# A change to a kernel

A Trainium2 kernel in raw Bass. Each change is traced through the code before it is run; then its result is given, and at the end why.

## The inputs

From the reference program:

~~~python
kernel_name = 'mk_macaron_d1_jaxref_r8_b28879'
_drawn_inputs = setup_inputs
def setup_inputs(seed: int=0):
    np.random.seed(seed)
    _w = jnp.asarray
    def _L0_attn_setup():
        import jax, jax.numpy as jnp
        import numpy as np
        D_MODEL = 256
        D_HEAD = 128
        N_HEADS = 16
        D_LATENT = 64
        B = 2
        S = 256
        key = jax.random.key(seed)
        ks = jax.random.split(key, 6)
        sc = 0.02
        return {'x': jax.random.normal(ks[0], (B, S, D_MODEL), jnp.float32), 'W_down': jax.random.normal(ks[1], (D_LATENT, D_MODEL), jnp.float32) * sc, 'W_uk': jax.random.normal(ks[2], (N_HEADS * D_HEAD, D_LATENT), jnp.float32) * sc, 'W_uv': jax.random.normal(ks[3], (N_HEADS * D_HEAD, D_LATENT), jnp.float32) * sc, 'W_q': jax.random.normal(ks[4], (N_HEADS * D_HEAD, D_MODEL), jnp.float32) * sc, 'W_o': jax.random.normal(ks[5], (D_MODEL, N_HEADS * D_HEAD), jnp.float32) * sc}
    _L0_attn_in = _L0_attn_setup()
    def _L0_ffn_setup():
        import jax, jax.numpy as jnp
        import numpy as np
        import math
        NUM_EXPERTS = 12
        TOP_K = 2
        CAP_FACTOR = 1.25
        key = jax.random.key(seed)
        k0, k1, k2, k3, k4 = jax.random.split(key, 5)
        B, S, H, F = (4, 512, 256, 32)
        hidden_states = jax.random.normal(k0, (B, S, H), jnp.float32)
        gate_w = jax.random.normal(k1, (NUM_EXPERTS, H), jnp.float32) * 0.02
        w1 = jax.random.normal(k2, (NUM_EXPERTS, F, H), jnp.float32) * 0.02
        w2 = jax.random.normal(k3, (NUM_EXPERTS, H, F), jnp.float32) * 0.02
        w3 = jax.random.normal(k4, (NUM_EXPERTS, F, H), jnp.float32) * 0.02
        return dict(hidden_states=hidden_states, gate_w=gate_w, w1=w1, w2=w2, w3=w3)
    _L0_ffn_in = _L0_ffn_setup()
    _d = {'L0_attn_x': _L0_attn_in['x'], 'L0_attn_W_down': _L0_attn_in['W_down'], 'L0_attn_W_uk': _L0_attn_in['W_uk'], 'L0_attn_W_uv': _L0_attn_in['W_uv'], 'L0_attn_W_q': _L0_attn_in['W_q'], 'L0_attn_W_o': _L0_attn_in['W_o'], 'L0_ffn_gate_w': _L0_ffn_in['gate_w'], 'L0_ffn_w1': _L0_ffn_in['w1'], 'L0_ffn_w2': _L0_ffn_in['w2'], 'L0_ffn_w3': _L0_ffn_in['w3']}
    _x0 = _d['L0_attn_x']
    _d['L0_attn_x'] = jax.random.normal(jax.random.fold_in(jax.random.key(seed), 1), (2, 512, 256), dtype=_x0.dtype)
    del _x0
    return _d
def setup_inputs(seed=0):
    import zlib
    import numpy as np
    out = dict(_drawn_inputs(seed))
    spreads = {}
    factors = {'L0_attn_W_down': 7.206,
     'L0_attn_W_uk': 8.0,
     'L0_attn_W_uv': 6.324,
     'L0_attn_W_q': 8.0,
     'L0_attn_W_o': 6.436,
     'L0_ffn_gate_w': 8.0,
     'L0_ffn_w1': 8.0,
     'L0_ffn_w2': 8.0,
     'L0_ffn_w3': 8.0}
    for name, (base, spread) in spreads.items():
        noise = np.random.default_rng([zlib.crc32(name.encode()), seed]).standard_normal(out[name].shape)
        drawn = base * np.exp(spread * noise) if base else spread * noise
        out[name] = jnp.asarray(drawn.astype(out[name].dtype))
    for name, factor in factors.items():
        out[name] = (out[name] * factor).astype(out[name].dtype)
    return out
~~~

## The kernel

This version passes the check below. Parts that the changes do not touch are left out, as marked.

~~~python
import concourse.bass as bass
from concourse import mybir
from contextlib import ExitStack
def bass_macaron_moe_mla_moe(
    nc: bass.Bass,
    x_in: bass.AP,
    W_down: bass.AP,
    W_uk: bass.AP,
    W_uv: bass.AP,
    W_q: bass.AP,
    W_o: bass.AP,
    gate_w: bass.AP,
    w1: bass.AP,
    w2: bass.AP,
    w3: bass.AP,
    out: bass.AP,
):
    F32 = mybir.dt.float32
    BF16 = mybir.dt.bfloat16
    FP16 = mybir.dt.float16
    I32 = mybir.dt.int32
    ALU = mybir.AluOpType
    ACT = mybir.ActivationFunctionType
    AX = mybir.AxisListType
    P = 128
    B, SEQ, D = x_in.shape
    T = B * SEQ
    NB = T // P
    SB = SEQ // P
    DC = D // P
    HALF = T // 2
    HB = HALF // P
    E, F, _ = w1.shape
    EF = E * F
    FC = EF // P
    EPC = P // F
    CAP = -(-T * 5 // (E * 4))
    LAT = W_down.shape[0]
    H = W_uk.shape[0] // P
    NP = H // 2
    SCALE = 1.0 / float(P) ** 0.5
    EPS = 1e-5
    HUGE = 1.5e38
    HEAD_UNITS = [[(0, 2, 0), (0, 0, 3 * P)], [(0, 3, 0)], [(0, 1, 0), (1, 1, 2 * P)],
                  [(1, 2, 0), (1, 0, 3 * P)], [(1, 3, 0)]]
    HU = len(HEAD_UNITS)
    UNITS = 2 * HU
    SEQ_DONE = {2: 0, 4: 1}
    SCORE_BANK = [0, 1, 2, 0, 1, 2, 0, 1, 2, 1]
    HELD_BY = [-4, -1, -2, 0, 1, 2, 3, 4, 5, 7]
    x_d = x_in.rearrange("b s d -> (b s) d").rearrange("(n p) d -> p n d", p=P)
    out_d = out.rearrange("b s d -> (b s) d").rearrange("(n p) d -> p n d", p=P)
    ctx = ExitStack()
    with ctx:
        def sb(name, shape, dt):
            return ctx.enter_context(nc.sbuf_tensor(name, shape, dt))
        def sem(name):
            return ctx.enter_context(nc.semaphore(name))
# ... lines 59 to 61 left out
        onesb = sb("onesb", [P, P], BF16)
# ... lines 63 to 66 left out
        X = sb("X", [P, NB, D], F32)
        xn = sb("xn", [P, NB, D], F32)
        xT = sb("xT", [P, DC, T], F32)
        xT_hi = sb("xT_hi", [P, DC, T], FP16)
# ... lines 71 to 99 left out
        w3n = sb("w3n", [P, FC, D], F32)
# ... lines 101 to 103 left out
        gateT = sb("gateT", [P, DC, E], F32)
# ... lines 105 to 127 left out
        nmax = sb("nmax", [P, UNITS, 2], F32)
        rsum = sb("rsum", [P, B, SB], F32)
        cst = sb("cst", [P, B, SB, LAT], F32)
        bank = [ctx.enter_context(nc.psum_tensor(f"bank{i}", [P, 512], F32)) for i in range(8)]
        ld = {n: sem(f"ld_{n}") for n in ("x0", "x1", "gate", "w1", "w3", "w2", "wd", "wq", "wuk", "wuv", "wo")}
        consts = sem("consts")
        const_step = sem("const_step")
        var_ready = [sem(f"var_ready{i}") for i in range(3)]
        std_ready = [sem(f"std_ready{i}") for i in range(3)]
        xn_ready = [sem(f"xn_ready{i}") for i in range(3)]
        xT_ps = [sem(f"xT_ps{i}") for i in range(3)]
        xT_32 = [sem(f"xT_32_{i}") for i in range(2)]
        xThi_ready = [sem(f"xThi_ready{i}") for i in range(3)]
        xTlo_ready = [sem(f"xTlo_ready{i}") for i in range(3)]
        lg_ps = [sem(f"lg_ps{i}") for i in range(2)]
# ... lines 143 to 150 left out
        z_ready = [sem(f"z_ready{i}") for i in range(2)]
# ... lines 152 to 156 left out
        hTlo_dve = [sem(f"hTlo_dve{i}") for i in range(2)]
        y_ps = [sem(f"y_ps{i}") for i in range(2)]
        x_added = [sem(f"x_added{i}") for i in range(3)]
        w_ps = sem("w_ps")
        w_hi = sem("w_hi")
        w_lo = sem("w_lo")
        m_ps = sem("m_ps")
        m_hi = sem("m_hi")
        m_lo = sem("m_lo")
        woT_ps = sem("woT_ps")
        woT_ready = sem("woT_ready")
        n_ps = sem("n_ps")
        n_hi = sem("n_hi")
# ... lines 170 to 197 left out
        def weight_splits():
            for n, wT in enumerate((w1T, w3T)):
                for c in range(DC):
                    yield bank[2 * n + c][:, 0:EF], [t[:, c, :] for t in wT]
            yield bank[4][:, 0:2 * D], [t[:, 0:2, :].rearrange("p j d -> p (j d)") for t in w2T]
            yield bank[5][:, 0:D], [t[:, 2, :] for t in w2T]
            src = bank[5][:, D:D + DC * LAT].rearrange("p (c l) -> p c l", c=DC)
            yield src.unsqueeze(2).to_broadcast([P, DC, 2, LAT]), [t[:, :, :, :] for t in wdT]
        N_W = 2 * DC + 3
        GATE_AT = D + DC * LAT
        def tokens(t):
            return slice(t * HALF, (t + 1) * HALF)
        def blk(n):
            return slice(n * P, (n + 1) * P)
        def beyond(i, j):
            return isinstance(i, int) and i * UNITS + j >= NP * UNITS
        @block.sync
        def _(sp):
            sp.dma_start(X[:, 0:HB, :], x_d[:, 0:HB, :]).then_inc(ld["x0"], 16)
            sp.dma_start(X[:, HB:NB, :], x_d[:, HB:NB, :]).then_inc(ld["x1"], 16)
            sp.dma_start(gaten[:, :], gate_w).then_inc(ld["gate"], 16)
            for c in range(DC):
                sp.dma_start(w2n[:, c, :].rearrange("p (e f) -> p e f", e=E),
                             w2[:, blk(c), :].rearrange("e p f -> p e f")).then_inc(ld["w2"], 16)
            sp.dma_start(wdn[:, :], W_down).then_inc(ld["wd"], 16)
            sp.dma_start(wq, W_q.rearrange("(h p) d -> p h d", p=P)).then_inc(ld["wq"], 16)
            sp.dma_start(wuk[:, :, :], W_uk.rearrange("(h p) l -> p h l", p=P)).then_inc(ld["wuk"], 16)
            sp.dma_start(wo, W_o.rearrange("(c p) n -> p c n", p=P)).then_inc(ld["wo"], 16)
            sp.dma_start(wuv[:, :, :], W_uv.rearrange("(h p) l -> p h l", p=P)).then_inc(ld["wuv"], 16)
            sp.wait_ge(woT_ready, 8)
            with sp.Fori(0, NP) as i:
                for t in range(2):
                    sp.wait_ge(u_lo, i * 2 + (t + 1))
                    for side in range(2):
                        for part in range(2):
                            sp.dma_start(uc[LAT * part:LAT * (part + 1), bass.ds(i * 2 + side, 1), tokens(t)],
                                         stage[LAT * side:LAT * (side + 1), 0, part:part + 1, tokens(t)]).then_inc(u_moved[t], 16)
            for n in range(NB):
                sp.wait_ge(x_added[2], n + 1)
                sp.dma_start(out_d[:, n, :], X[:, n, :]).then_inc(stored, 16)
            sp.wait_ge(stored, 16 * NB)
        @block.gpsimd
        def _(pool):
            nc.gpsimd.memset(ident[:, :], 0.0)
            nc.gpsimd.memset(tri[:, :], 1.0)
            nc.gpsimd.memset(onesb[:, :], 1.0)
            nc.gpsimd.memset(maskneg[:, :], 0.0)
            nc.gpsimd.memset(sel[:, :, :], 0.0)
            nc.gpsimd.memset(lat[:, :, LAT:LAT + 1], 1.0)
            nc.gpsimd.iota(rank_i[:, :, :], pattern=[[0, NB], [-1, E]], base=E, channel_multiplier=0).then_inc(const_step, 1)
            pool.wait_ge(const_step, 1)
            nc.gpsimd.affine_select(out=ident[:, :], in_=ident[:, :], compare_op=ALU.not_equal, fill=1.0,
                                    base=0, pattern=[[-1, P]], channel_multiplier=1)
            nc.gpsimd.affine_select(out=tri[:, :], in_=tri[:, :], compare_op=ALU.is_ge, fill=0.0,
                                    base=0, pattern=[[1, P]], channel_multiplier=-1)
            nc.gpsimd.affine_select(out=maskneg[:, :], in_=maskneg[:, :], compare_op=ALU.is_ge, fill=-1e30,
                                    base=0, pattern=[[-1, P]], channel_multiplier=1)
            nc.gpsimd.tensor_copy(rank[:, :, :], rank_i[:, :, :])
            nc.gpsimd.affine_select(out=sel[:, :, :], in_=sel[:, :, :], compare_op=ALU.not_equal, fill=1.0,
                                    base=0, pattern=[[EPC, FC], [1, EPC], [0, F]], channel_multiplier=-1).then_inc(const_step, 1)
            pool.wait_ge(const_step, 2)
            nc.gpsimd.tensor_copy(identb[:, :], ident[:, :])
            nc.gpsimd.affine_select(out=sel[:, :, :], in_=sel[:, :, :], compare_op=ALU.not_equal, fill=1.0,
                                    base=E, pattern=[[EPC, FC], [1, EPC], [0, F]], channel_multiplier=-1).then_inc(consts, 1)
            def ffn(L):
                k = 0
                for t in range(2):
                    for c in range(DC):
                        k += 1
                        pool.wait_ge(xThi_ready[2 * L], k)
                        nc.gpsimd.tensor_tensor(xT_lo[:, c, tokens(t)], xT[:, c, tokens(t)], xT_hi[:, c, tokens(t)],
                                                ALU.subtract).then_inc(xTlo_ready[2 * L], 1)
                for s in range(0, 2 * FC, 2):
                    t, j = divmod(s, FC)
                    pool.wait_ge(hThi_ready[L], s + 1)
                    nc.gpsimd.tensor_tensor(hT_lo[:, j, tokens(t)], g[:, j, tokens(t)], hT_hi[:, j, tokens(t)],
                                            ALU.subtract).then_inc(hTlo_pool[L], 1)
            ffn(0)
            pool.wait_ge(n_hi, 4)
            with pool.Fori(0, H - 1) as h:
                for b in range(B):
                    pool.wait_ge(ctx_free, h * B + (B + b + 1))
                    nc.gpsimd.tensor_copy(c_hi[:, SB * b:SB * (b + 1), bass.ts(h, LAT)], cst[:, b, :, :]).then_inc(chi_ready, 1)
                    pool.wait_ge(chi_ready, h * B + (b + 1))
                    nc.gpsimd.tensor_tensor(c_lo[:, SB * b:SB * (b + 1), bass.ts(h, LAT)], cst[:, b, :, :],
                                            c_hi[:, SB * b:SB * (b + 1), bass.ts(h, LAT)], ALU.subtract).then_inc(clo_ready, 1)
            ffn(1)
        @block.scalar
        def _(act):
            act.dma_start(w1n[:, :, :], w1.rearrange("e f d -> (e f) d").rearrange("(j p) d -> p j d", p=P)).then_inc(ld["w1"], 16)
            act.dma_start(w3n[:, :, :], w3.rearrange("e f d -> (e f) d").rearrange("(j p) d -> p j d", p=P)).then_inc(ld["w3"], 16)
            def layernorm_std(i, t):
                act.wait_ge(var_ready[i], t + 1)
                half = slice(t * HB, (t + 1) * HB)
                nc.scalar.activation(std[:, half], ve[:, half], ACT.Sqrt).then_inc(std_ready[i], 1)
            def split_xT(L, t):
                for c in range(DC):
                    act.wait_ge(xT_32[L], DC * t + c + 1)
                    nc.scalar.copy(xT_hi[:, c, tokens(t)], xT[:, c, tokens(t)]).then_inc(xThi_ready[2 * L], 1)
            def ffn(L):
                def copy_h1(s):
                    act.wait_ge(h_ps[L], s + 1)
                    if s >= 2:
                        act.wait_ge(z_ready[L], s - 1)
                    nc.scalar.copy(h1c[:, s % 2, :], bank[2 * (s % 2)][:, :]).then_inc(h1_ready[L], 1)
                def silu(s):
                    t, j = divmod(s, FC)
                    act.wait_ge(z_ready[L], s + 1)
                    nc.scalar.activation(g[:, j, tokens(t)], g[:, j, tokens(t)], ACT.Silu).then_inc(silu_ready[L], 1)
                def split_h(s):
                    t, j = divmod(s, FC)
                    act.wait_ge(hw_ready[L], s + 1)
                    nc.scalar.copy(hT_hi[:, j, tokens(t)], g[:, j, tokens(t)]).then_inc(hThi_ready[L], 1)
                copy_h1(0)
                copy_h1(1)
                split_xT(L, 1)
                silu(0)
                silu(1)
                act.wait_ge(dlt_ready[L], 1)
                nc.scalar.activation(e2[:, :], dlt[:, :], ACT.Exp).then_inc(e2_ready[L], 1)
                for s in range(2, 2 * FC - 1):
                    copy_h1(s)
                    if s > 2:
                        silu(s - 1)
                split_h(0)
                copy_h1(5)
                silu(4)
                split_h(1)
                silu(5)
                for s in range(2, 2 * FC):
                    split_h(s)
            layernorm_std(0, 0)
            for k, (src, dst) in enumerate(weight_splits()):
                act.wait_ge(w_ps, N_W if k >= N_W - 2 else k + 1)
                nc.scalar.copy(dst[0], src).then_inc(w_hi, 1)
                if k == 2 * DC - 1:
                    split_xT(0, 0)
                    layernorm_std(0, 1)
            ffn(0)
            for k in range(4):
                act.wait_ge(m_ps, k + 1)
                c, hg = divmod(k, 2)
                nc.scalar.activation(Mq[0][:, c, 8 * hg:8 * hg + 8, :].rearrange("p h l -> p (h l)"), bank[4 + k][:, :],
                                     ACT.Copy, scale=SCALE).then_inc(m_hi, 1)
            layernorm_std(1, 0)
            layernorm_std(1, 1)
            for k in range(8):
                act.wait_ge(woT_ps, k + 1)
                nc.scalar.copy(woT[:, 2 * k:2 * k + 2, :].rearrange("p h d -> p (h d)"), bank[k % 4][:, :]).then_inc(woT_ready, 1)
            for k in range(2 * DC):
                t, c = divmod(k, DC)
                act.wait_ge(xT_ps[1], k + 1)
                nc.scalar.copy(xT_hi[:, c, tokens(t)], bank[k][:, :]).then_inc(xThi_ready[1], 1)
            def split_queries(i, t):
                if not isinstance(i, int):
                    act.wait_ge(u_moved[t], i * 64)
                act.wait_ge(u_ps, i * 2 + (t + 1))
                nc.scalar.copy(stage[:, 0, 0, tokens(t)], bank[7][:, :]).then_inc(u_hi, 1)
            def exponent(i, j):
                u = j % UNITS
                act.wait_ge(max_ready, i * UNITS + (j + 1))
                for n, (b, q, at) in enumerate(HEAD_UNITS[u % HU]):
                    cols = slice(at, at + P * (q + 1))
                    last = nc.scalar.activation(prob[:, u % 2, cols], bank[SCORE_BANK[u]][:, cols], ACT.Exp,
                                                bias=nmax[:, u, n:n + 1])
                last.then_inc(prob_ready, 1)
            def split(i, j):
                act.wait_ge(pT_ps, i * UNITS + (j + 1))
                nc.scalar.copy(pT_hi[:, j % 2, :], bank[3 + j % 2][:, :]).then_inc(pThi_ready, 1)
            def attention_step(i, j, queries=True):
                if not beyond(i, j + 3):
                    exponent(i, j + 3)
                if queries and j in (1, 3):
                    split_queries(i + 1, j // 2)
                if not beyond(i, j + 2):
                    split(i, j + 2)
            split_queries(0, 0)
            for t in range(2):
                act.wait_ge(lat_ps, t + 1)
                nc.scalar.copy(latT_hi[:, tokens(t)], bank[4 + t][:, :]).then_inc(lat_hi, 1)
            act.wait_ge(lat_ps, 3)
            nc.scalar.copy(lat[:, :, 0:LAT], bank[6][:, :].rearrange("p (n l) -> p n l", n=NB)).then_inc(lat_hi, 1)
            split_queries(0, 1)
            for k in range(4):
                act.wait_ge(n_ps, k + 1)
                nc.scalar.copy(Nv[0][:, 2 * k:2 * k + 2, :].rearrange("p h d -> p (h d)"), bank[k][:, :]).then_inc(n_hi, 1)
            exponent(0, 0)
            exponent(0, 1)
# ... lines 386 to 392 left out
            for j in range(1, UNITS):
                attention_step(NP - 1, j, queries=False)
                if j in (UNITS - 2, UNITS - 1):
                    b = j - (UNITS - 2)
                    act.wait_ge(ctx_free, (H - 1) * B + B + b + 1)
                    nc.scalar.copy(c_hi[:, SB * b:SB * (b + 1), (H - 1) * LAT:H * LAT], cst[:, b, :, :]).then_inc(chi_last, 1)
            def context_hi(r, waited):
                act.wait_ge(cT_ps, waited)
                nc.scalar.copy(stage[:, r, 0, :], bank[2 * r][:, :].bitcast(BF16)).then_inc(cThi_ready, 1)
            context_hi(0, 1)
            with act.Fori(0, NB // 2 - 1) as i:
# ... lines 404 to 411 left out
        def _(dve):
            steps = [0]
            def link(ins):
                steps[0] += 1
                ins.then_inc(dve_step, 1)
                dve.wait_ge(dve_step, steps[0])
            def variances(i, t):
                half = range(HB * t, HB * (t + 1))
                if i == 0:
                    dve.wait_ge(ld[f"x{t}"], 16)
                for n in half:
                    last = nc.vector.bn_stats(st[:, n, :], X[:, n, :])
                link(last)
                for n in half:
                    last = nc.vector.bn_aggr(mv[:, n, :], st[:, n, :])
                link(last)
                nc.vector.tensor_scalar_add(ve[:, HB * t:HB * (t + 1)], mv[:, HB * t:HB * (t + 1), 1], EPS).then_inc(var_ready[i], 1)
            def normalise_tokens(i, t):
                dve.wait_ge(std_ready[i], t + 1)
                link(nc.vector.reciprocal(rstd[:, HB * t:HB * (t + 1)], std[:, HB * t:HB * (t + 1)]))
                for n in range(HB * t, HB * (t + 1)):
                    nc.vector.tensor_scalar(xn[:, n, :], X[:, n, :], mv[:, n, 0:1], rstd[:, n:n + 1],
                                            ALU.subtract, ALU.mult).then_inc(xn_ready[i], 1)
            def copy_xT(L, t):
                for c in range(DC):
                    dve.wait_ge(xT_ps[2 * L], DC * t + c + 1)
                    nc.vector.tensor_copy(xT[:, c, tokens(t)], bank[6 - 2 * t + c][:, :]).then_inc(xT_32[L], 1)
            def split_weights(ks):
                for k, (src, dst) in enumerate(weight_splits()):
                    if k in ks:
                        dve.wait_ge(w_hi, N_W if k >= N_W - 2 else k + 1)
                        nc.vector.tensor_tensor(dst[1], src, dst[0], ALU.subtract).then_inc(w_lo, 1)
            def over_experts(v):
                return v.unsqueeze(2).to_broadcast([P, NB, E])
            def choose(src, k):
                link(nc.vector.reduce_max(top[:, k, :], src, AX.X))
                link(nc.vector.tensor_tensor(eq[:, :, :], src, over_experts(top[:, k, :]), ALU.is_equal))
                link(nc.vector.tensor_tensor(tb[:, :, :], eq[:, :, :], rank[:, :, :], ALU.mult))
                link(nc.vector.reduce_max(tr[:, k, :], tb[:, :, :], AX.X))
                link(nc.vector.tensor_tensor(chosen[:, k, :, :], tb[:, :, :], over_experts(tr[:, k, :]), ALU.is_equal))
            def ffn(L):
                def product(s):
                    t, j = divmod(s, FC)
                    dve.wait_ge(h1_ready[L], s + 1)
                    nc.vector.tensor_tensor(g[:, j, tokens(t)], h1c[:, s % 2, :], bank[2 * (s % 2) + 1][:, :],
                                            ALU.mult).then_inc(z_ready[L], 1)
                def weigh(s):
                    t, j = divmod(s, FC)
                    dve.wait_ge(wexp_ps[L], s + 1)
                    dve.wait_ge(silu_ready[L], s + 1)
                    nc.vector.tensor_tensor(g[:, j, tokens(t)], g[:, j, tokens(t)], bank[5 + 2 * (s % 2)][:, :],
                                            ALU.mult).then_inc(hw_ready[L], 1)
                def split_h(s):
                    t, j = divmod(s, FC)
                    dve.wait_ge(hThi_ready[L], s + 1)
                    nc.vector.tensor_tensor(hT_lo[:, j, tokens(t)], g[:, j, tokens(t)], hT_hi[:, j, tokens(t)],
                                            ALU.subtract).then_inc(hTlo_dve[L], 1)
                product(0)
                product(1)
                dve.wait_ge(lg_ps[L], 1)
                link(nc.vector.tensor_copy(lg[:, :, :], bank[6][:, 0:NB * E].rearrange("p (n e) -> p n e", n=NB)))
                choose(lg[:, :, :], 0)
                link(nc.vector.tensor_scalar(cp[:, :, :], chosen[:, 0, :, :], -0.5, -2.0 * HUGE, ALU.add, ALU.mult))
                link(nc.vector.tensor_tensor(l2[:, :, :], lg[:, :, :], cp[:, :, :], ALU.min))
                choose(l2[:, :, :], 1)
                nc.vector.tensor_tensor(dlt[:, :], top[:, 1, :], top[:, 0, :], ALU.subtract).then_inc(dlt_ready[L], 1)
                dve.wait_ge(dlt_ready[L], 1)
                product(2)
                dve.wait_ge(e2_ready[L], 1)
                link(nc.vector.tensor_scalar_add(den[:, :], e2[:, :], 1.0))
                link(nc.vector.reciprocal(rec[:, :], den[:, :]))
                nc.vector.tensor_scalar(rw[:, 0, :], rec[:, :], 0.5, None, ALU.mult)
                link(nc.vector.scalar_tensor_tensor(out=rw[:, 1, :], in0=rec[:, :], scalar=0.5, in1=e2[:, :],
                                                    op0=ALU.mult, op1=ALU.mult))
# ... lines 486 to 491 left out
                    last = nc.vector.tensor_tensor(kept[:, k, :, :], kept[:, k, :, :], over_experts(rw[:, k, :]), ALU.mult)
                link(last)
                link(nc.vector.tensor_tensor(wgt[:, :, :], kept[:, 0, :, :], kept[:, 1, :, :], ALU.add))
                link(nc.vector.tensor_copy(wgt_hl[:, :, 0, :], wgt[:, :, :]))
                nc.vector.tensor_tensor(wgt_hl[:, :, 1, :], wgt[:, :, :], wgt_hl[:, :, 0, :],
                                        ALU.subtract).then_inc(wgt_ready[L], 1)
                product(3)
                dve.wait_ge(wgtT_ps[L], 1)
                nc.vector.tensor_copy(wgtT[:, :], bank[6][0:2 * E, :].bitcast(BF16)).then_inc(wgtT_ready[L], 1)
                product(4)
                weigh(0)
                weigh(1)
                product(5)
                weigh(2)
                split_h(1)
                weigh(3)
                weigh(4)
                split_h(3)
                weigh(5)
                split_h(5)
                for n in range(NB):
                    dve.wait_ge(y_ps[L], n + 1)
                    nc.vector.tensor_tensor(X[:, n, :], X[:, n, :], bank[n % 4][:, 0:D], ALU.add).then_inc(x_added[2 * L], 1)
                dve.wait_ge(x_added[2 * L], NB)
            variances(0, 0)
            normalise_tokens(0, 0)
            split_weights(range(2 * DC))
            copy_xT(0, 0)
            variances(0, 1)
            normalise_tokens(0, 1)
            split_weights(range(2 * DC, N_W))
            nc.vector.tensor_copy(gateT[:, :, :], bank[5][:, GATE_AT:GATE_AT + DC * E].rearrange("p (c e) -> p c e", c=DC)).then_inc(w_lo, 1)
            copy_xT(0, 1)
            dve.wait_ge(consts, 1)
            ffn(0)
            variances(1, 0)
            variances(1, 1)
            for k in range(4):
                dve.wait_ge(m_hi, k + 1)
# ... lines 531 to 536 left out
            for k in range(2 * DC):
                t, c = divmod(k, DC)
                dve.wait_ge(xThi_ready[1], k + 1)
                nc.vector.tensor_tensor(xT_lo[:, c, tokens(t)], bank[k][:, :], xT_hi[:, c, tokens(t)],
                                        ALU.subtract).then_inc(xTlo_ready[1], 1)
            def split_queries(i, t):
                dve.wait_ge(u_hi, i * 2 + (t + 1))
                nc.vector.tensor_tensor(stage[:, 0, 1, tokens(t)], bank[7][:, :], stage[:, 0, 0, tokens(t)],
                                        ALU.subtract).then_inc(u_lo, 1)
            def row_max(i, j):
                u = j % UNITS
                dve.wait_ge(s_ps, i * UNITS + (j + 1))
                parts = HEAD_UNITS[u % HU]
                src = bank[SCORE_BANK[u]]
                if len({q for _, q, _ in parts}) == 1:
                    last = nc.vector.tensor_reduce(nmax[:, u, 0:len(parts)], src[:, :].rearrange("p (a n) -> p a n", a=len(parts)),
                                                   AX.X, ALU.max, negate=True)
                else:
                    for n, (b, q, at) in enumerate(parts):
                        last = nc.vector.tensor_reduce(nmax[:, u, n:n + 1], src[:, at:at + P * (q + 1)], AX.X, ALU.max, negate=True)
                last.then_inc(max_ready, 1)
            def split(i, j):
                dve.wait_ge(pThi_ready, i * UNITS + (j + 1))
                nc.vector.tensor_tensor(pT_lo[:, j % 2, :], bank[3 + j % 2][:, :], pT_hi[:, j % 2, :],
                                        ALU.subtract).then_inc(pTlo_ready, 1)
            def normalise(i, side, b):
                src = bank[5 + b][:, 0:SB * (LAT + 1)].rearrange("p (q l) -> p q l", q=SB)
                dve.wait_ge(ctx_ps, i * (2 * B) + (side * B + b + 1))
                nc.vector.reciprocal(rsum[:, b, :], src[:, :, LAT]).then_inc(rsum_ready, 1)
                dve.wait_ge(clo_ready, i * (2 * B) + (side * B + 1 + b))
                dve.wait_ge(rsum_ready, i * (2 * B) + (side * B + b + 1))
                nc.vector.tensor_tensor(cst[:, b, :, :], src[:, :, 0:LAT],
                                        rsum[:, b, :].unsqueeze(2).to_broadcast([P, SB, LAT]), ALU.mult).then_inc(ctx_free, 1)
            def attention_step(i, j, queries=True):
                if not beyond(i, j + 1):
                    split(i, j + 1)
                if queries and j in (1, 3):
                    split_queries(i + 1, j // 2)
                if not beyond(i, j + 4):
                    row_max(i, j + 4)
                side, unit = divmod(j - 1, HU)
                if j and unit in SEQ_DONE:
                    normalise(i, side, SEQ_DONE[unit])
# ... lines 580 to 607 left out
            def context_lo(r, waited):
                dve.wait_ge(cThi_ready, waited)
                nc.vector.tensor_copy(stage[:, r, 1, :], bank[2 * r + 1][:, :].bitcast(BF16)).then_inc(cTlo_ready, 1)
            def add_attention(r, n, waited):
                dve.wait_ge(attn_ps, waited)
                nc.vector.tensor_tensor(X[:, bass.ds(n, 1), :], X[:, bass.ds(n, 1), :],
                                        bank[4 + r][:, 0:D].unsqueeze(1), ALU.add).then_inc(x_added[1], 1)
            context_lo(0, 1)
            with dve.Fori(0, NB // 2 - 1) as i:
# ... lines 617 to 619 left out
                add_attention(1, i * 2 + 1, i * 2 + 2)
            dve.wait_ge(x_added[1], NB - 2)
            variances(2, 0)
            context_lo(1, NB)
            add_attention(0, NB - 2, NB - 1)
            normalise_tokens(2, 0)
            copy_xT(1, 0)
            add_attention(1, NB - 1, NB)
            dve.wait_ge(x_added[1], NB)
            variances(2, 1)
            normalise_tokens(2, 1)
            copy_xT(1, 1)
            ffn(1)
        @block.tensor
        def _(pe):
            mm = nc.tensor.matmul
            def split_product(dst, left, right, K, start=True, stop=True):
                terms = [(0, 0, k) for k in range(K)] + [(0, 1, k) for k in range(K)] + [(1, 0, k) for k in range(K)]
                for n, (a, b, k) in enumerate(terms):
                    last = mm(dst, left(k)[a], right(k)[b], start=start and n == 0, stop=stop and n == len(terms) - 1)
                return last
            def transpose_xn(i, t, banks):
                pe.wait_ge(xn_ready[i], HB * (t + 1))
                for c in range(DC):
                    for n in range(HB):
                        last = nc.tensor.transpose(bank[banks + c][:, blk(n)], xn[:, HB * t + n, blk(c)], ident[:, :])
                    last.then_inc(xT_ps[i], 1)
            def ffn(L):
                def hidden(s, between=()):
                    t, j = divmod(s, FC)
                    done = 0
                    between = list(between)
                    pe.wait_ge(xThi_ready[2 * L], DC * (t + 1))
                    if s >= 2:
                        pe.wait_ge(z_ready[L], s - 1)
                    for part, wparts in ((0, (0, 1)), (1, (0,))):
                        if part:
                            pe.wait_ge(xTlo_ready[2 * L], DC * (t + 1))
                        for n, wT in enumerate((w1T, w3T)):
                            for w in wparts:
                                for k in range(DC):
                                    last = mm(bank[2 * (s % 2) + n][:, :], wT[w][:, k, blk(j)], (xT_hi, xT_lo)[part][:, k, tokens(t)],
                                              start=(part == 0 and w == 0 and k == 0), stop=(part == 1 and k == DC - 1))
                                    done += 1
                                    if between and between[0][0] == done:
                                        between.pop(0)[1]()
                    last.then_inc(h_ps[L], 1)
                def spread(s):
                    t, j = divmod(s, FC)
                    if s >= 2:
                        pe.wait_ge(hw_ready[L], s - 1)
                    mm(bank[5 + 2 * (s % 2)][:, :], sel[:, j, :], wgtT[:, tokens(t)], start=True, stop=True).then_inc(wexp_ps[L], 1)
                if L == 0:
                    pe.wait_ge(w_lo, 2 * DC)
                hidden(0)
                hidden(1)
                if L == 0:
                    pe.wait_ge(w_lo, N_W + 1)
                else:
                    pe.wait_ge(x_added[1], NB)
                transpose_xn(2 * L, 1, 4)
                for t in range(2):
                    pe.wait_ge(xT_32[L], DC * (t + 1))
                    for n in range(HB * t, HB * (t + 1)):
                        for c in range(DC):
                            last = mm(bank[6][:, n * E:(n + 1) * E], xT[:, c, blk(n)], gateT[:, c, :], start=(c == 0), stop=(c == DC - 1))
                last.then_inc(lg_ps[L], 1)
                def positions():
                    pe.wait_ge(dlt_ready[L], 1)
                    picks = chosen[:, :, :, :].rearrange("p s n e -> p (s n e)")
                    G = 2 * NB
                    mm(bank[5][:, 0:G * E], tri[:, :], picks, start=True, stop=False)
                    for k in range(1, G):
                        last = mm(bank[5][:, k * E:G * E], onesb[:, :], picks[:, 0:(G - k) * E], start=False, stop=(k == G - 1))
                    last.then_inc(pos_ps[L], 1)
                def transpose_weights():
                    pe.wait_ge(wgt_ready[L], 1)
                    for n in range(NB):
                        last = nc.tensor.transpose(bank[6][0:2 * E, :].bitcast(BF16)[:, blk(n)],
                                                   wgt_hl[:, n, :, :].rearrange("p a e -> p (a e)"), identb[:, :])
                    last.then_inc(wgtT_ps[L], 1)
                def first_spreads():
                    pe.wait_ge(wgtT_ready[L], 1)
                    spread(0)
                    spread(1)
                hidden(2)
                hidden(3, [(6, positions)])
                hidden(4, [(2, transpose_weights)])
                hidden(5, [(6, first_spreads)])
                for s in range(2, 2 * FC):
                    spread(s)
                pe.wait_ge(z_ready[L], 2 * FC)
                for n in range(NB):
                    t = n // HB
                    pe.wait_ge(hThi_ready[L], FC * (t + 1))
                    if n >= 4:
                        pe.wait_ge(x_added[2 * L], n - 3)
                    for part, wparts in ((0, (0, 1)), (1, (0,))):
                        if part:
                            pe.wait_ge(hTlo_pool[L], (2, 3)[t])
                            pe.wait_ge(hTlo_dve[L], (1, 3)[t])
                        for w in wparts:
                            for k in range(FC):
                                last = mm(bank[n % 4][:, 0:D], (hT_hi, hT_lo)[part][:, k, blk(n)], w2T[w][:, k, :],
                                          start=(part == 0 and w == 0 and k == 0), stop=(part == 1 and k == FC - 1))
                    last.then_inc(y_ps[L], 1)
            pe.wait_ge(consts, 1)
            for n, (wn, key) in enumerate(((w1n, "w1"), (w3n, "w3"))):
                pe.wait_ge(ld[key], 16)
                for c in range(DC):
                    for j in range(FC):
                        last = nc.tensor.transpose(bank[2 * n + c][:, blk(j)], wn[:, j, blk(c)], ident[:, :])
                    last.then_inc(w_ps, 1)
            transpose_xn(0, 0, 6)
            pe.wait_ge(ld["w2"], 16 * DC)
            for j in range(FC):
                for c in range(DC):
                    at = (j % 2) * D + c * P
                    last = nc.tensor.transpose(bank[4 + j // 2][:, at:at + P], w2n[:, c, blk(j)], ident[:, :])
                if j >= 1:
                    last.then_inc(w_ps, 1)
            pe.wait_ge(ld["gate"], 16)
            pe.wait_ge(ld["wd"], 16)
            for c in range(DC):
                nc.tensor.transpose(bank[5][:, GATE_AT + c * E:GATE_AT + (c + 1) * E], gaten[:, blk(c)], ident[0:E, 0:E])
# ... lines 745 to 747 left out
            ffn(0)
            pe.wait_ge(ld["wq"], 16)
            pe.wait_ge(ld["wuk"], 16)
            for k in range(4):
                c, hg = divmod(k, 2)
                for h in range(8):
                    last = mm(bank[4 + k][:, LAT * h:LAT * (h + 1)], wq[:, 8 * hg + h, blk(c)], wuk[:, 8 * hg + h, :], start=True, stop=True)
                last.then_inc(m_ps, 1)
            pe.wait_ge(x_added[0], NB)
            pe.wait_ge(ld["wo"], 16)
            for k in range(8):
                if k >= 4:
# ... lines 760 to 768 left out
            def queries(i, t):
                if not (isinstance(i, int) and t == 0):
                    pe.wait_ge(u_lo, i * 2 + t)
                split_product(bank[7][:, :],
                              lambda k: [m[:, k, bass.ds(i * 2, 2), :].rearrange("p h l -> p (h l)") for m in Mq],
                              lambda k: [xT_hi[:, k, tokens(t)], xT_lo[:, k, tokens(t)]], DC).then_inc(u_ps, 1)
# ... lines 775 to 791 left out
            def transposes(i, j):
                pe.wait_ge(prob_ready, i * UNITS + (j + 1))
                if not (isinstance(i, int) and i == 0 and j < 2):
                    pe.wait_ge(pTlo_ready, i * UNITS + (j - 1))
                for k in range(SB):
                    last = nc.tensor.transpose(bank[3 + j % 2][:, blk(k)], prob[:, j % 2, blk(k)], ident[:, :])
                last.then_inc(pT_ps, 1)
# ... lines 799 to 813 left out
            def attention_step(i, j, with_queries=True):
                if not beyond(i, j + 4):
                    scores(i, j + 4)
                if with_queries and j in (1, 3):
                    queries(i + 1, j // 2)
                context(i, j)
                if not beyond(i, j + 2):
                    transposes(i, j + 2)
# ... lines 822 to 856 left out
            def transpose_context(r, n):
                for part, src in enumerate((c_hi, c_lo)):
                    for k in range(NP):
                        last = nc.tensor.transpose(bank[2 * r + part][:, :].bitcast(BF16)[:, blk(k)], src[:, n, blk(k)], identb[:, :])
                last.then_inc(cT_ps, 1)
            def project(r, waited):
                pe.wait_ge(cTlo_ready, waited)
                split_product(bank[4 + r][:, 0:D],
                              lambda k: [stage[:, r, part, blk(k)] for part in range(2)],
                              lambda k: [m[:, k, :] for m in Nv], NP).then_inc(attn_ps, 1)
# ... lines 867 to 877 left out
_INS = ['L0_attn_x', 'L0_attn_W_down', 'L0_attn_W_uk', 'L0_attn_W_uv', 'L0_attn_W_q', 'L0_attn_W_o',
        'L0_ffn_gate_w', 'L0_ffn_w1', 'L0_ffn_w2', 'L0_ffn_w3']
_OUTS = [((2, 512, 256), 'float32')]
def kernel(**inputs):
# ... lines 882 to 887 left out
    for name in _INS:
        a = _np.ascontiguousarray(inputs[name])
        arrays[f"in_{name}_dram"] = a
        args.append(nc.dram_tensor(f"in_{name}_dram", a.shape, _mybir.dt.from_np(a.dtype), kind="ExternalInput").ap())
    for i, (shape, dtype) in enumerate(_OUTS):
        dt = _mybir.dt.from_np(_np.dtype(dtype))
        args.append(nc.dram_tensor(f"out_{i}_dram", shape, dt, kind="ExternalOutput").ap())
# ... lines 895 to 899 left out
~~~

## The check

Each version is built for the chip and then run in the instruction-level simulator with its race detector on. The run must end, and the outputs must be finite and agree with the reference within bounds. A version can fail by a data race, a semaphore race, a deadlock, NaN or inf, wrong values, a read of memory that it has not written, or a refusal by the build. The simulator fills memory that was never written with NaN and refuses most reads of bytes that still belong to an earlier tile.

## Change 1, to the kernel above

~~~diff
--- before.py
+++ after.py
@@ -131,6 +131,7 @@
         bank = [ctx.enter_context(nc.psum_tensor(f"bank{i}", [P, 512], F32)) for i in range(8)]
         ld = {n: sem(f"ld_{n}") for n in ("x0", "x1", "gate", "w1", "w3", "w2", "wd", "wq", "wuk", "wuv", "wo")}
         consts = sem("consts")
+        ones_ready = sem("ones_ready")
         const_step = sem("const_step")
         var_ready = [sem(f"var_ready{i}") for i in range(3)]
         std_ready = [sem(f"std_ready{i}") for i in range(3)]
@@ -160,6 +161,7 @@
         w_ps = sem("w_ps")
         w_hi = sem("w_hi")
         w_lo = sem("w_lo")
+        gateT_ready = sem("gateT_ready")
         m_ps = sem("m_ps")
         m_hi = sem("m_hi")
         m_lo = sem("m_lo")
@@ -213,8 +215,8 @@
             return isinstance(i, int) and i * UNITS + j >= NP * UNITS
         @block.sync
         def _(sp):
-            sp.dma_start(X[:, 0:HB, :], x_d[:, 0:HB, :]).then_inc(ld["x0"], 16)
-            sp.dma_start(X[:, HB:NB, :], x_d[:, HB:NB, :]).then_inc(ld["x1"], 16)
+            sp.dma_start(X[:, 0:HB // 2, :], x_d[:, 0:HB // 2, :]).then_inc(ld["x0"], 16)
+            sp.dma_start(w3n[:, :, :], w3.rearrange("e f d -> (e f) d").rearrange("(j p) d -> p j d", p=P)).then_inc(ld["w3"], 16)
             sp.dma_start(gaten[:, :], gate_w).then_inc(ld["gate"], 16)
             for c in range(DC):
                 sp.dma_start(w2n[:, c, :].rearrange("p (e f) -> p e f", e=E),
@@ -238,9 +240,9 @@
             sp.wait_ge(stored, 16 * NB)
         @block.gpsimd
         def _(pool):
+            nc.gpsimd.memset(onesb[:, :], 1.0).then_inc(ones_ready, 1)
             nc.gpsimd.memset(ident[:, :], 0.0)
             nc.gpsimd.memset(tri[:, :], 1.0)
-            nc.gpsimd.memset(onesb[:, :], 1.0)
             nc.gpsimd.memset(maskneg[:, :], 0.0)
             nc.gpsimd.memset(sel[:, :, :], 0.0)
             nc.gpsimd.memset(lat[:, :, LAT:LAT + 1], 1.0)
@@ -264,10 +266,10 @@
                 for t in range(2):
                     for c in range(DC):
                         k += 1
-                        pool.wait_ge(xThi_ready[2 * L], k)
+                        pool.wait_ge(xThi_ready[2 * L] if t else xT_32[L], k)
                         nc.gpsimd.tensor_tensor(xT_lo[:, c, tokens(t)], xT[:, c, tokens(t)], xT_hi[:, c, tokens(t)],
                                                 ALU.subtract).then_inc(xTlo_ready[2 * L], 1)
-                for s in range(0, 2 * FC, 2):
+                for s in (0, 1, 3):
                     t, j = divmod(s, FC)
                     pool.wait_ge(hThi_ready[L], s + 1)
                     nc.gpsimd.tensor_tensor(hT_lo[:, j, tokens(t)], g[:, j, tokens(t)], hT_hi[:, j, tokens(t)],
@@ -284,16 +286,20 @@
             ffn(1)
         @block.scalar
         def _(act):
+            act.dma_start(X[:, HB // 2:HB, :], x_d[:, HB // 2:HB, :]).then_inc(ld["x0"], 16)
             act.dma_start(w1n[:, :, :], w1.rearrange("e f d -> (e f) d").rearrange("(j p) d -> p j d", p=P)).then_inc(ld["w1"], 16)
-            act.dma_start(w3n[:, :, :], w3.rearrange("e f d -> (e f) d").rearrange("(j p) d -> p j d", p=P)).then_inc(ld["w3"], 16)
+            act.dma_start(X[:, HB:NB, :], x_d[:, HB:NB, :]).then_inc(ld["x1"], 16)
             def layernorm_std(i, t):
                 act.wait_ge(var_ready[i], t + 1)
                 half = slice(t * HB, (t + 1) * HB)
                 nc.scalar.activation(std[:, half], ve[:, half], ACT.Sqrt).then_inc(std_ready[i], 1)
             def split_xT(L, t):
                 for c in range(DC):
-                    act.wait_ge(xT_32[L], DC * t + c + 1)
-                    nc.scalar.copy(xT_hi[:, c, tokens(t)], xT[:, c, tokens(t)]).then_inc(xThi_ready[2 * L], 1)
+                    act.wait_ge(xT_32[L] if t else xT_ps[2 * L], DC * t + c + 1)
+                    nc.scalar.copy(xT_hi[:, c, tokens(t)], xT[:, c, tokens(t)] if t else bank[6 + c][:, :]).then_inc(xThi_ready[2 * L], 1)
+                if t == 0:
+                    for c in range(DC):
+                        nc.scalar.copy(xT[:, c, tokens(t)], bank[6 + c][:, :]).then_inc(xT_32[L], 1)
             def ffn(L):
                 def copy_h1(s):
                     act.wait_ge(h_ps[L], s + 1)
@@ -315,16 +321,18 @@
                 silu(1)
                 act.wait_ge(dlt_ready[L], 1)
                 nc.scalar.activation(e2[:, :], dlt[:, :], ACT.Exp).then_inc(e2_ready[L], 1)
-                for s in range(2, 2 * FC - 1):
-                    copy_h1(s)
-                    if s > 2:
-                        silu(s - 1)
+                copy_h1(2)
+                copy_h1(3)
+                silu(2)
+                silu(3)
                 split_h(0)
+                split_h(1)
+                copy_h1(4)
+                silu(4)
+                split_h(2)
                 copy_h1(5)
-                silu(4)
-                split_h(1)
                 silu(5)
-                for s in range(2, 2 * FC):
+                for s in range(3, 2 * FC):
                     split_h(s)
             layernorm_std(0, 0)
             for k, (src, dst) in enumerate(weight_splits()):
@@ -332,7 +340,8 @@
                 nc.scalar.copy(dst[0], src).then_inc(w_hi, 1)
                 if k == 2 * DC - 1:
                     split_xT(0, 0)
-                    layernorm_std(0, 1)
+            nc.scalar.copy(gateT[:, :, :], bank[5][:, GATE_AT:GATE_AT + DC * E].rearrange("p (c e) -> p c e", c=DC)).then_inc(gateT_ready, 1)
+            layernorm_std(0, 1)
             ffn(0)
             for k in range(4):
                 act.wait_ge(m_ps, k + 1)
@@ -418,7 +427,7 @@
             def variances(i, t):
                 half = range(HB * t, HB * (t + 1))
                 if i == 0:
-                    dve.wait_ge(ld[f"x{t}"], 16)
+                    dve.wait_ge(ld[f"x{t}"], 16 * (2 - t))
                 for n in half:
                     last = nc.vector.bn_stats(st[:, n, :], X[:, n, :])
                 link(last)
@@ -432,10 +441,10 @@
                 for n in range(HB * t, HB * (t + 1)):
                     nc.vector.tensor_scalar(xn[:, n, :], X[:, n, :], mv[:, n, 0:1], rstd[:, n:n + 1],
                                             ALU.subtract, ALU.mult).then_inc(xn_ready[i], 1)
-            def copy_xT(L, t):
+            def copy_xT(L):
                 for c in range(DC):
-                    dve.wait_ge(xT_ps[2 * L], DC * t + c + 1)
-                    nc.vector.tensor_copy(xT[:, c, tokens(t)], bank[6 - 2 * t + c][:, :]).then_inc(xT_32[L], 1)
+                    dve.wait_ge(xT_ps[2 * L], DC + c + 1)
+                    nc.vector.tensor_copy(xT[:, c, tokens(1)], bank[4 + c][:, :]).then_inc(xT_32[L], 1)
             def split_weights(ks):
                 for k, (src, dst) in enumerate(weight_splits()):
                     if k in ks:
@@ -476,7 +485,6 @@
                 choose(l2[:, :, :], 1)
                 nc.vector.tensor_tensor(dlt[:, :], top[:, 1, :], top[:, 0, :], ALU.subtract).then_inc(dlt_ready[L], 1)
                 dve.wait_ge(dlt_ready[L], 1)
-                product(2)
                 dve.wait_ge(e2_ready[L], 1)
                 link(nc.vector.tensor_scalar_add(den[:, :], e2[:, :], 1.0))
                 link(nc.vector.reciprocal(rec[:, :], den[:, :]))
@@ -495,19 +503,20 @@
                 link(nc.vector.tensor_copy(wgt_hl[:, :, 0, :], wgt[:, :, :]))
                 nc.vector.tensor_tensor(wgt_hl[:, :, 1, :], wgt[:, :, :], wgt_hl[:, :, 0, :],
                                         ALU.subtract).then_inc(wgt_ready[L], 1)
-                product(3)
+                product(2)
                 dve.wait_ge(wgtT_ps[L], 1)
                 nc.vector.tensor_copy(wgtT[:, :], bank[6][0:2 * E, :].bitcast(BF16)).then_inc(wgtT_ready[L], 1)
-                product(4)
+                product(3)
                 weigh(0)
                 weigh(1)
+                product(4)
+                weigh(2)
+                weigh(3)
+                split_h(2)
                 product(5)
-                weigh(2)
-                split_h(1)
-                weigh(3)
                 weigh(4)
-                split_h(3)
                 weigh(5)
+                split_h(4)
                 split_h(5)
                 for n in range(NB):
                     dve.wait_ge(y_ps[L], n + 1)
@@ -516,12 +525,10 @@
             variances(0, 0)
             normalise_tokens(0, 0)
             split_weights(range(2 * DC))
-            copy_xT(0, 0)
             variances(0, 1)
+            split_weights(range(2 * DC, N_W))
             normalise_tokens(0, 1)
-            split_weights(range(2 * DC, N_W))
-            nc.vector.tensor_copy(gateT[:, :, :], bank[5][:, GATE_AT:GATE_AT + DC * E].rearrange("p (c e) -> p c e", c=DC)).then_inc(w_lo, 1)
-            copy_xT(0, 1)
+            copy_xT(0)
             dve.wait_ge(consts, 1)
             ffn(0)
             variances(1, 0)
@@ -623,12 +630,11 @@
             context_lo(1, NB)
             add_attention(0, NB - 2, NB - 1)
             normalise_tokens(2, 0)
-            copy_xT(1, 0)
             add_attention(1, NB - 1, NB)
             dve.wait_ge(x_added[1], NB)
             variances(2, 1)
             normalise_tokens(2, 1)
-            copy_xT(1, 1)
+            copy_xT(1)
             ffn(1)
         @block.tensor
         def _(pe):
@@ -671,19 +677,24 @@
                     mm(bank[5 + 2 * (s % 2)][:, :], sel[:, j, :], wgtT[:, tokens(t)], start=True, stop=True).then_inc(wexp_ps[L], 1)
                 if L == 0:
                     pe.wait_ge(w_lo, 2 * DC)
+                def logits(n):
+                    if n % HB == 0:
+                        pe.wait_ge(xT_32[L], DC * (n // HB + 1))
+                    for c in range(DC):
+                        last = mm(bank[6][:, n * E:(n + 1) * E], xT[:, c, blk(n)], gateT[:, c, :], start=(c == 0), stop=(c == DC - 1))
+                    if n == NB - 1:
+                        last.then_inc(lg_ps[L], 1)
+                def second_half():
+                    if L == 0:
+                        pe.wait_ge(gateT_ready, 1)
+                        pe.wait_ge(w_lo, N_W)
+                    else:
+                        pe.wait_ge(x_added[1], NB)
+                    transpose_xn(2 * L, 1, 4)
                 hidden(0)
-                hidden(1)
-                if L == 0:
-                    pe.wait_ge(w_lo, N_W + 1)
-                else:
-                    pe.wait_ge(x_added[1], NB)
-                transpose_xn(2 * L, 1, 4)
-                for t in range(2):
-                    pe.wait_ge(xT_32[L], DC * (t + 1))
-                    for n in range(HB * t, HB * (t + 1)):
-                        for c in range(DC):
-                            last = mm(bank[6][:, n * E:(n + 1) * E], xT[:, c, blk(n)], gateT[:, c, :], start=(c == 0), stop=(c == DC - 1))
-                last.then_inc(lg_ps[L], 1)
+                hidden(1, [(8, second_half)] + [(8 + 0 + n, lambda n=n: logits(n)) for n in range(HB)])
+                for n in range(HB, NB):
+                    logits(n)
                 def positions():
                     pe.wait_ge(dlt_ready[L], 1)
                     picks = chosen[:, :, :, :].rearrange("p s n e -> p (s n e)")
@@ -698,19 +709,20 @@
                         last = nc.tensor.transpose(bank[6][0:2 * E, :].bitcast(BF16)[:, blk(n)],
                                                    wgt_hl[:, n, :, :].rearrange("p a e -> p (a e)"), identb[:, :])
                     last.then_inc(wgtT_ps[L], 1)
-                def first_spreads():
+                def spreads(*chunks):
                     pe.wait_ge(wgtT_ready[L], 1)
-                    spread(0)
-                    spread(1)
+                    for s in chunks:
+                        spread(s)
                 hidden(2)
-                hidden(3, [(6, positions)])
-                hidden(4, [(2, transpose_weights)])
-                hidden(5, [(6, first_spreads)])
-                for s in range(2, 2 * FC):
-                    spread(s)
-                pe.wait_ge(z_ready[L], 2 * FC)
+                hidden(3, [(6, positions), (12, transpose_weights)])
+                hidden(4, [(6, lambda: spreads(0, 1))])
+                hidden(5, [(4, lambda: spreads(2, 3))])
+                spread(4)
                 for n in range(NB):
                     t = n // HB
+                    if n == 2:
+                        spread(5)
+                        pe.wait_ge(z_ready[L], 2 * FC)
                     pe.wait_ge(hThi_ready[L], FC * (t + 1))
                     if n >= 4:
                         pe.wait_ge(x_added[2 * L], n - 3)
@@ -723,7 +735,10 @@
                                 last = mm(bank[n % 4][:, 0:D], (hT_hi, hT_lo)[part][:, k, blk(n)], w2T[w][:, k, :],
                                           start=(part == 0 and w == 0 and k == 0), stop=(part == 1 and k == FC - 1))
                     last.then_inc(y_ps[L], 1)
-            pe.wait_ge(consts, 1)
+            pe.wait_ge(ones_ready, 1)
+            for _ in range(12):
+                mm(bank[7][:, :], onesb[:, :], onesb[:, :].unsqueeze(1).to_broadcast([P, 512 // P, P]), start=True, stop=True)
+            pe.wait_ge(const_step, 2)
             for n, (wn, key) in enumerate(((w1n, "w1"), (w3n, "w3"))):
                 pe.wait_ge(ld[key], 16)
                 for c in range(DC):
~~~

### Trace

**Step 1. Hunks in order.**
- New semaphores `ones_ready` and `gateT_ready`.
- SP loads half of X's first half and `w3n`. ACT loads the other quarter of X, then `w1n`, then `X[:, HB:NB]`. The DVE waits become `16 * (2 - t)`.
- Pool: `onesb` memset first with an increment; first-half `xT_lo` waits `xT_32`; lo-splits are s = 0, 1, 3.
- ACT: `split_xT` for t = 0 reads banks 6 and 7 and writes both `xT_hi` and `xT`; ffn order changed; ACT copies `gateT` out of bank 5.
- DVE: `copy_xT` keeps t = 1 only; product, weigh and split order changed; lo-splits are 2, 4, 5.
- PE: `logits(n)` and `second_half` are handed to `hidden(1)` through `between`; `transpose_weights` and the spreads move; 12 warm-up matmuls go into bank 7; `const_step` 2 replaces `consts` 1.

Sizes: T=1024, NB=8, HB=4, DC=2, FC=3, E=12, N_W=7.

**Step 2. Loads.** `ld["x0"]` receives 16 from SP and 16 from ACT, and DVE waits for 32, the sum of both, so no partial count can satisfy it. `ld["x1"]` is waited at 16. `w3n` keeps its own semaphore, and PE waits `ld[key]` at 16. The Trainium skill's DMA page warns about intermediate counts on a shared semaphore; the full total avoids that.

**Step 3. Constants and warm-up.** Is `ident` complete at `const_step` 2? Its `affine_select` precedes the incrementing `sel` one on Pool. Each core finishes its share of one instruction before starting the next, and completion needs all eight cores, so yes. `identb`, `tri` and `sel` are used by PE behind `dlt_ready`, `wgt_ready` and `wgtT_ready`, which DVE raises after `dve.wait_ge(consts, 1)`. The warm-up reads `onesb` after `ones_ready`, written by the memset carrying that increment. It streams 4 × 128 = 512 bf16 columns into one bank, and PE itself overwrites bank 7 later in `transpose_xn(0, 0, 6)`.

**Step 4. `xT_32` now has two writers.** ACT gives 1 and 2, DVE gives 3 and 4. Can a DVE increment come before ACT's? DVE needs `xT_ps` 3, from `second_half` inside `hidden(1)`. Before it, `hidden(0)` waits `xTlo_ready` ≥ 2, and Pool raised that after `xT_32` 1 and 2. The order is closed for both L. Pool's read of `xT_hi` is behind the ACT copies of `xT`, which follow the hi copies on the ACT queue. For t = 1 Pool waits `xThi_ready` 3 and 4, which ACT raises after `xT_32` 3 and 4.

**Step 5. `gateT`.** ACT's last weight splits wait `w_ps` 7. The gate transposes precede the left-out `wd` transposes on PE; their increment line is unseen. ACT then reads bank 5. DVE's splits k = 5 and 6 wait `w_hi` 7 and also read bank 5, and nothing printed orders them against the ACT `gateT` copy. The Trainium skill's PSUM page counts a read against a read in one bank and quadrant as a collision. This is a possible overlap of reads; whether the check counts it depends on its treatment of read pairs. It stays open as a lesser candidate.

**Step 6. `between` in `hidden(1)`.** The list is
`[(8, second_half)] + [(8 + 0 + n, lambda n=n: logits(n)) for n in range(HB)]`,
that is 8, 8, 9, 10, 11. The consumer is
`if between and between[0][0] == done: between.pop(0)[1]()`,
an `if`, reached once per matmul. By hand: part 0 has 2 × 2 × 2 = 8 matmuls, part 1 has 2 × 1 × 2 = 4.
- `done` = 8: the head is `second_half`; it is popped and run.
- `done` = 9: the head is (8, logits 0), and 8 ≠ 9, so nothing is popped.
- `done` = 10, 11, 12: the same head, no match.

`logits(0)` to `logits(3)` are never emitted. The loop after it, `for n in range(HB, NB)`, emits only n = 4 to 7. Nothing later drains the list.

**Step 7. What the missing logits leave.** Does something hang? `lg_ps` is raised at n = 7, which is emitted, so DVE goes on. `logits(4)` waits `xT_32` ≥ 4, so its write to bank 6 follows ACT's reads. DVE copies `bank[6][:, 0:NB * E]`, columns 0 to 95. Columns 48 to 95 are logits of blocks 4 to 7. Columns 0 to 47 still hold what `transpose_xn(2 * L, 0, 6)` put there in L = 0: layer-normalised activations, written and finite. For L = 1 the corresponding call lies in left-out lines, but L = 0 suffices. No unwritten memory is read, and no NaN arises.

`choose` therefore ranks experts for tokens 0 to 511 by transposed features instead of gate products. Both the selected experts and the weights from `e2` are wrong. Capacity positions are counted over all blocks, so later tokens may be affected too. The result is added into X and feeds attention and the second ffn.

**Step 8. Could the ffn reorder deadlock first?** In `hidden(3)`, positions run at 6 and `transpose_weights` at 12, distinct counts. DVE raises `wgt_ready` before `product(2)`; `product(2)` needs `h1_ready` 3, which ACT gives after its Exp. `hidden(4)` needs `z_ready` 3 from `product(2)`, before DVE's `wgtT_ps` wait. `spreads(0, 1)` follow `wgtT_ready`. `weigh(0)` and `weigh(1)` release ACT's `split_h(0)` and `split_h(1)`, then `copy_h1(4)`. `spreads(2, 3)` in `hidden(5)` need `hw_ready` 1 and 2. DVE `split_h(2)` needs `hThi_ready` 3, given before ACT's `copy_h1(5)`, then `product(5)`. `spread(4)` needs `hw_ready` 3, `spread(5)` needs 4. No cycle.

**Step 9. Output matmuls.** For t = 0: pool 2 covers s = 0, 1, and DVE 1 covers s = 2. For t = 1: pool 3 adds s = 3, and DVE 3 adds s = 4, 5. Block 0 overwrites bank 0 after `hThi_ready` 3, behind ACT's `copy_h1(4)`. Block 1 overwrites bank 1 after block 0's `hTlo_dve` 1, behind `product(4)`. Blocks 2 and 3 follow `z_ready` 6. All closed.

**Step 10. Weighing.** The dropped `logits(0..3)` are certain on every schedule and give finite, wrong routing for half the tokens. The bank 5 read pair in step 5 is only a possible fault, though it would come earlier in time. The forecast is a run that ends with finite outputs that disagree with the reference.

Verdict before the run: it gives wrong values (chance of passing: 3 in 100).

### Result

The version failed with a data race.

~~~text
PsumBankConflict: PSUM bank conflict (core 0): DVE READ(bank5) and the earlier Activation READ(bank5) both use PSUM bank 5, partitions 0-31, and nothing orders them: the earlier instruction is Activation instruction #16 and engine DVE is only synchronized with Activation instructions through #15.
Prior Instruction I-274 : ACT TensorCopy out=[dt.float32@gateT_set:[[24, 128], [1, 24]]] in=[dt.float32@bank5_set+384:[[512, 128], [1, 24]]]  update:S[gateT_ready]++1
Current Instruction I-641 : DVE TensorTensor wait:S[w_hi]>=7 out=[dt.bfloat16@w2T_lo_set+512:[[768, 128], [1, 256]]] in=[dt.float32@bank5_set:[[512, 128], [1, 256]], dt.bfloat16@w2T_hi_set+512:[[768, 128], [1, 256]]] op=AluOpType.subtract  update:S[w_lo]++1
~~~

## Trying a fix

Step 5 found it: I-274 is ACT's `gateT` copy (instruction #16, bank 5 offset 384); I-641 is DVE's k = 5 split, whose `w_hi` 7 reaches only #15. DVE needs `gateT_ready` before splits 5 and 6. Step 6's dropped logits need a draining `while` too.

~~~diff
--- before.py
+++ after.py
@@ -450,4 +450,6 @@
                     if k in ks:
                         dve.wait_ge(w_hi, N_W if k >= N_W - 2 else k + 1)
+                        if k == N_W - 2:
+                            dve.wait_ge(gateT_ready, 1)
                         nc.vector.tensor_tensor(dst[1], src, dst[0], ALU.subtract).then_inc(w_lo, 1)
             def over_experts(v):
@@ -668,5 +670,5 @@
                                               start=(part == 0 and w == 0 and k == 0), stop=(part == 1 and k == DC - 1))
                                     done += 1
-                                    if between and between[0][0] == done:
+                                    while between and between[0][0] == done:
                                         between.pop(0)[1]()
                     last.then_inc(h_ps[L], 1)
~~~

Both DVE reads of bank 5 now follow ACT's `gateT` copy, which waits for nothing that DVE raises later, so no cycle arises. The `while` runs `second_half` and `logits(0)` at 8 and the rest at 9 to 11; `xT_32` 2 guards bank 6 and the accumulating banks 2 and 3 are untouched. What remains at risk is the reordered second ffn and its left-out lines, where another unordered bank pair could show. A pass is likely. Chance of passing: 88 in 100.

The patched version passed the check.

The run confirms that the pair on bank 5 is ordered and no other fault stops the patched version, which was not run on a chip. The wait on `gateT_ready` cures the conflict; splits 5 and 6 give up their overlap with ACT's copy. The change of `if` to `while` was not run alone, so the wrong values from the dropped logits rest on the code.

## Why change 1 failed

Two engines may not read one PSUM bank and quadrant without an order between them, disjoint columns included; the rule comes from the message and the Trainium skill's PSUM page. Before the change DVE made the `gateT` copy in its own queue, and ACT's last bank 5 reads ended with `w_hi` 7.

On a chip an overlap raises `PSUM_COLLISION` and mostly returns wrong data; whether these two overlap is timing, not run, likely when DVE is already waiting.

The trace in hindsight. Step 5 found the exact pair and then left it open: "whether the check counts it depends on its treatment of read pairs". The check's own fault list names a data race, under which the result files this bank conflict, and the PSUM page that the step cites gives ScalarE reads against VectorE reads as a measured collision. Step 10 then ranked the dropped logits first because the overlap was "only a possible fault". A detector of ordering needs no actual overlap: an unordered pair suffices, and this one has no order on any schedule. It also comes before the place of the dropped logits, since `second_half` waits `w_lo` ≥ N_W.

Steps 6 and 7 hold by the printed code, but the wrong values were never run: the conflict stopped the first run, and the patched version already had `while between and between[0][0] == done`, which takes both entries at 8.

To carry over. When a PSUM read moves to another engine, check that every other engine's access to that bank in the same 32-partition quadrants, reads and disjoint columns included, is ordered before or after the moved read by semaphores; count an unordered pair as certain for a race detector.
